# A change to a kernel

A Trainium2 kernel in raw Bass. Each change is traced through the code before it is run; then its result is given, and at the end why.

## The inputs

From the reference program:

~~~python
kernel_name = 'mk_metaformer_d1_conv_nchw512_r4_e4b340'
~~~

The reference program's inputs, by name, type and shape:

~~~text
x: float32 [16, 128, 32, 32]
L0_conv_Wq: float32 [8, 128, 16]
L0_conv_Wk: float32 [8, 128, 16]
L0_conv_Wv: float32 [8, 128, 16]
L0_conv_Wproj: float32 [128, 128]
L0_conv_bproj: float32 [128]
L0_ffn_w_gating: float32 [128, 16]
L0_ffn_w1: float32 [16, 128, 512]
L0_ffn_w2: float32 [16, 512, 128]
~~~

## The kernel

This version passes the check below. Parts that the changes do not touch are left out, as marked.

~~~python
from contextlib import ExitStack
import concourse.bass as bass
from concourse import mybir
FP32 = mybir.dt.float32
F32R = mybir.dt.float32r
BF16 = mybir.dt.bfloat16
I32 = mybir.dt.int32
ALU = mybir.AluOpType
ACT = mybir.ActivationFunctionType
AX = mybir.AxisListType
P = 128
B, C, T = 16, 128, 1024
H, D = 8, 16
HG = 4
G = H // HG
TB = T // P
HALF = T // 2
SCALE = 1.0 / float(D) ** 0.5
LN1_EPS, LN2_EPS = 1e-6, 1e-5
STAGES = G * 2
UNITS = TB * HG
SLOTS = STAGES * UNITS
LEAD = 46
MSLOT = 26
RING = 3
PRING = 16
NORMS = 14
BUSY = (3, 4, 5, 6, 7, 18, 19, 20, 21)
WEIGH_AT = [(0, None)] * UNITS
for _n in range(-1, UNITS // 4 - 1):
    for _part in range(2):
        WEIGH_AT[(4 * _n + 5 if _n else 7) + (1 if _n == 0 else 2) * _part] = (_n, _part)
Q_PART = (0, 0, 1)
K_PART = (0, 1, 0)
STACK = 16 * len(Q_PART)
MPARTS = 2
SIDES = 2
LAYERS = HG // SIDES
SIDE = P // SIDES
MROWS = MPARTS * HG
E = 16
HID = 512
HC = HID // P
CAP = T * 2 * 2 // E
GATE_EPS = 1e-9
REG = B * T + P
ROWW = C + 4
SKIP = 1 << 20
BLOCKS = 2 * B * T // P + E
XR = 8
WR = 4
WLEAD = 2
TAB_STEPS = 15
ROUTE_A, ROUTE_B = 23, 30
def wait(eng, sem, value):
    if isinstance(value, int) and value <= 0:
        return
    eng.wait_ge(sem, value)
def wait_apart(eng, passed, sem, value):
    wait(eng, sem, value)
    if not isinstance(value, int):
        eng.sem_inc(passed, 1)
def ring_free(n):
    return n - RING + 1 if n % SLOTS >= SLOTS % RING else n - SLOTS % RING + 1
def norms_before(b, s):
    return NORMS * b + (-4, 0, 3, 6, 10)[s + 1]
def metaformer(nc, x, wq, wk, wv, wproj, bproj, wgate, w1, w2, out):
    ctx = ExitStack()
    with ctx:
        def sb(name, shape, dt=FP32):
            return ctx.enter_context(nc.sbuf_tensor("sb_" + name, shape, dt))
        def sem(name):
            return ctx.enter_context(nc.semaphore(name))
        x_v = x.rearrange("b c h w -> b c (h w)")
        out_v = out.rearrange("b c h w -> b c (h w)")
        sorted_rows = nc.dram_tensor("sorted_rows", (E * REG + P, ROWW), FP32, kind="Internal").ap()
        expert_out = nc.dram_tensor("expert_out", (2 * B * T, C), FP32, kind="Internal").ap()
        w2_dram = nc.dram_tensor("w2_dram", (E, HID, C), FP32, kind="Internal").ap()
        table_dram = nc.dram_tensor("table_dram", (2, 3 * P), I32, kind="Internal").ap()
        arena_a = sb("arena_a", [P, PRING * HALF])
        probs = arena_a[:, :].rearrange("p (u t) -> p u t", u=PRING)
# ... lines 82 to 86 left out
        stacks_f = arena_b[:, :].bitcast(FP32).rearrange("p (o g l t) -> p o g l t", o=2, g=G, l=LAYERS)
# ... lines 88 to 95 left out
        def cut(n):
            nonlocal at
            at += n
            return arena_c[:, at - n:at]
# ... lines 100 to 113 left out
        v_pad = arena_d[:, :].rearrange("p (j h d) -> p j h d", j=TB, h=H)
# ... lines 115 to 138 left out
        before = counts[:, 0:TB * 3 * E].rearrange("p (j m e) -> p j m e", j=TB, m=3)
# ... lines 140 to 171 left out
        banks = ctx.enter_context(nc.psum_tensor("banks", [P, 8, HALF], FP32))
        ps_score, ps_max = banks[:, 0:RING], banks[:, RING:2 * RING]
        ps_pv, misc = banks[:, 6], banks[:, 7]
# ... lines 175 to 177 left out
        key_rows = sem("key_rows")
# ... lines 179 to 195 left out
        v_placed = sem("v_placed")
# ... lines 197 to 203 left out
        scores_ready = sem("scores_ready")
        exp_done = sem("exp_done")
        pv_done = sem("pv_done")
        norm_steps = sem("norm_steps")
# ... lines 208 to 249 left out
        y_summed = sem("y_summed")
        yt_psum = sem("yt_psum")
        out_ready = sem("out_ready")
        out_stored = [sem(f"out_stored{s}") for s in range(2)]
        gp_passed = sem("gp_passed")
        sp_passed = sem("sp_passed")
        dve_passed = sem("dve_passed")
        SETUP = 19
        SETUP_IDENT = 2
        KEY_ROWS = SIDES
        WEIGHTS = (2 + 1 + H + 1 + 1) * 16
        STACKED = 2 * len(Q_PART) * SIDES * 16
        block = ctx.enter_context(nc.Block())
        @block.sync
        def _(sp):
            def load_x(b):
                wait_apart(sp, sp_passed, xt_psum, 2 * b)
                sp.dma_start(x_in[:, :], x_v[b] if isinstance(b, int) else x_v[bass.ds(b, 1)].rearrange(
                    "a c t -> (a c) t")).then_inc(x_loaded, 16)
            def load_res(b):
                wait_apart(sp, sp_passed, x1_stored, 16 * b)
                wait_apart(sp, sp_passed, lg_psum, b)
                wait_apart(sp, sp_passed, tt_psum, 2 * b)
                sp.dma_start(res[:, :], x_v[b] if isinstance(b, int) else x_v[bass.ds(b, 1)].rearrange(
                    "a c t -> (a c) t")).then_inc(res_loaded, 16)
            def stack(b, g):
                wait_apart(sp, sp_passed, scores_ready, SLOTS * (b - 1) + 2 * UNITS * (g + 1))
                for o, part in ((0, Q_PART), (1, K_PART)):
                    wait_apart(sp, sp_passed, qk_parts, 8 * b + 4 * (o + 1))
                    for r, level in enumerate(part):
                        for s in range(SIDES):
                            to, of = SIDE * s + 16 * r, 64 * g + 32 * s
                            sp.dma_start(stacks_f[to:to + 16, o, g, :, :],
                                         parts[of:of + 32, o, level, :]).then_inc(stacked[g], 16)
            def load_m(b, s):
                g, half = s % STAGES // 2, s % 2
                wait_apart(sp, sp_passed, m_copied, STAGES * b + s + 1)
                for side in range(SIDES):
                    to = SIDE * side + STACK
                    sp.dma_start(stacks_f[to:to + MPARTS, 0, g, :, half * HALF:(half + 1) * HALF],
                                 m_row[MPARTS * LAYERS * side:MPARTS * LAYERS * (side + 1), :]).then_inc(m_loaded, 16)
            def store_x1(b):
                wait_apart(sp, sp_passed, x1_ready, 2 * (b + 1))
                dst = x1_all[:, b, :] if isinstance(b, int) else x1_all[:, bass.ds(b, 1), :].rearrange(
                    "p a t -> p (a t)")
                sp.dma_start(dst, x1[:, :]).then_inc(x1_stored, 16)
            sp.dma_start(x_in[:, :], x_v[0]).then_inc(x_loaded, 16)
            for o, w in ((0, wq), (1, wk)):
# ... lines 298 to 302 left out
                q = 32 * (h % HG) + D * (h // HG)
                sp.dma_start(wp_sb[q:q + D, :], wproj[h * D:(h + 1) * D, :]).then_inc(weights_in, 16)
            sp.dma_start(w2_dram.rearrange("e (c p) d -> (e c) (p d)", p=P),
                         w2.rearrange("e (c p) d -> (e c) (p d)", p=P)).then_inc(w2_copied_out, 16)
            sp.wait_ge(key_rows, KEY_ROWS)
            stack(0, 0)
            load_x(1)
            load_m(0, 0)
            def batch(b, first, last):
                stack(b, 1)
                if not first:
                    store_x1(b - 1)
                load_m(b, 1)
                if not last:
                    wait_apart(sp, sp_passed, xt_psum, 2 * (b + 2))
                    if not (isinstance(b, int) and b + 2 >= B):
                        load_x(b + 2)
                load_m(b, 2)
                if not last:
                    stack(b + 1, 0)
                load_res(b)
                load_m(b, 3)
                if not last:
                    load_m(b, 4)
# ... lines 327 to 330 left out
            batch(B - 1, False, True)
            sp.wait_ge(pv_done, 32 * B)
            sp.wait_ge(scattered, 256 * (B - 1))
            sp.dma_start(w1_all, w1.rearrange("e d h -> d e h")).then_inc(w1_loaded, 16)
# ... lines 335 to 340 left out
            def pad_half(half):
                sp.reg_load(pad_regs, pad_place[0:1, half * E // 2:(half + 1) * E // 2])
                for reg in pad_regs:
                    row = sp.snap(reg, min_val=0, max_val=E * REG)
                    sp.dma_start(sorted_rows[bass.ds(row, P), :], pad_row[:, :]).then_inc(pads_written, 16)
# ... lines 346 to 357 left out
            def load_block(r, s):
                i = XR * r + s
                row = sp.value_load(table[0:1, 1, i:i + 1] if isinstance(i, int) else table[0:1, 1, bass.ds(i, 1)],
                                    min_val=0, max_val=E * REG)
                wait_apart(sp, sp_passed, y_scaled, i - XR + 1)
                wait_apart(sp, sp_passed, dest_copied, i - XR + 1)
                sp.dma_start(blk_in[:, s, :], sorted_rows[bass.ds(row, P), :]).then_inc(blk_loaded[s], 16)
            for s in range(XR):
# ... lines 366 to 371 left out
            def load_y(r, s):
                b = 2 * r + s
                wait_apart(sp, sp_passed, yt_psum, 2 * (b - 1))
                for k in range(2):
                    sp.dma_start(y_in[:, s, k], expert_out[bass.ds(k * B * T + b * T, T), :].rearrange(
                        "(j p) d -> p j d", p=P)).then_inc(y_loaded[s], 16)
            def store_out(r, s):
                b = 2 * r + s
                wait_apart(sp, sp_passed, out_ready, 2 * (b + 1))
                sp.dma_start(out_v[bass.ds(b, 1)].rearrange("a c t -> (a c) t"), o_buf[:, s, :]).then_inc(
                    out_stored[s], 16)
# ... lines 383 to 393 left out
        def _(gp):
            n = 0
            def step(inst):
                nonlocal n
                n += 1
                inst.then_inc(setup, 1)
            def eye(view, pattern, cm, base_, op, fill):
                gp.wait_ge(setup, n)
                step(nc.gpsimd.affine_select(out=view, in_=view, compare_op=op, fill=fill, base=base_,
                                             pattern=pattern, channel_multiplier=cm))
# ... lines 404 to 419 left out
            gp.wait_ge(setup, n)
            for pattern, start, cm, num in (
                ([[0, TB], [-1, E]], E, 0, TB * E), ([[REG, E]], 0, 0, E),
                ([[P, TB], [B * T, 2]], 0, 1, TB * 2), ([[0, 1]], 0, 1, 1), ([[1, 3]], 0, 3, 3),
            ):
                step(nc.gpsimd.iota(iota_i[:, at_i:at_i + num], pattern=pattern, base=start, channel_multiplier=cm))
                at_i += num
            assert n == SETUP, n
            gp.wait_ge(setup, n)
            nc.gpsimd.memset(stacks_f[SIDE + 32:2 * SIDE, 1, :, :, :], 1.0).then_inc(key_rows, 1)
            gp.wait_ge(key_rows, KEY_ROWS)
            def ln_factors(b, which, eps, stats_done, done):
                wait_apart(gp, gp_passed, stats_done, 16 * (b + 1))
                nc.gpsimd.tensor_scalar(ln_var[:, which, :], mean_var[:, which, :, 1], 1.0, eps,
                                        ALU.mult, ALU.add).then_inc(done, 1)
                nc.gpsimd.tensor_scalar(neg_mean[:, which, :], mean_var[:, which, :, 0], -1.0, 0.0,
                                        ALU.mult, ALU.add).then_inc(done, 1)
                wait_apart(gp, gp_passed, done, 3 * b + 2)
                nc.gpsimd.tensor_tensor(out=rstd[:, which, :], in0=ln_var[:, which, :], in1=neg_half[:, :],
                                        op=ALU.pow).then_inc(done, 1)
                wait_apart(gp, gp_passed, done, 3 * b + 3)
            def normalise_x(b):
                ln_factors(b, 0, LN1_EPS, ln1_stats, ln1_scale)
                for j in range(TB):
                    nc.gpsimd.tensor_scalar(xt[:, j, :], xt[:, j, :], neg_mean[:, 0, j:j + 1], rstd[:, 0, j:j + 1],
                                            ALU.add, ALU.mult).then_inc(xt_normed, 1)
            def split_qk(b, i):
                o, half = i // 2, i % 2
                cols = slice(half * HALF, (half + 1) * HALF)
                wait_apart(gp, gp_passed, qk_copied, 4 * b + i + 1)
                nc.gpsimd.tensor_scalar(parts_r[:, o, 0, cols], parts[:, o, 1, cols], 1.0, 0.0, ALU.mult,
                                        ALU.add).then_inc(qk_parts, 1)
                wait_apart(gp, gp_passed, qk_parts, 8 * b + 2 * i + 1)
                nc.gpsimd.tensor_tensor(out=parts_r[:, o, 1, cols], in0=parts[:, o, 1, cols],
                                        in1=parts[:, o, 0, cols], op=ALU.subtract).then_inc(qk_parts, 1)
            def place_v(b, g):
                wait_apart(gp, gp_passed, v_copied, 2 * (b + 1))
                wait_apart(gp, gp_passed, pv_done, 32 * b - 32 + 16 * (g + 1))
                nc.gpsimd.tensor_scalar(v_pad[:, :, HG * g:HG * g + HG, 0:D], v_st[:, :, HG * g:HG * g + HG, :],
                                        1.0, 0.0, ALU.mult, ALU.add).then_inc(v_placed, 1)
            def add_bias(b):
                wait_apart(gp, gp_passed, res_loaded, 16 * (b + 1))
                r3 = res[:, :].rearrange("p (j c) -> p j c", j=TB)
                nc.gpsimd.tensor_tensor(out=r3, in0=r3, in1=bias[:, :].unsqueeze(1).to_broadcast([P, TB, C]),
                                        op=ALU.add).then_inc(res_ready, 1)
            def normalise_tokens(b):
                ln_factors(b, 1, LN2_EPS, ln2_stats, ln2_scale)
                wait_apart(gp, gp_passed, scattered, 256 * b)
                for j in range(TB):
                    nc.gpsimd.tensor_scalar(rows[:, 0, j, 0:C], tok[:, j, :], neg_mean[:, 1, j:j + 1],
                                            rstd[:, 1, j:j + 1], ALU.add, ALU.mult).then_inc(rows_normed, 1)
            def fold(out, tile, op, step, after):
                n, src = E // 2, tile
                while n:
                    dst = folds[:, :, 0:n] if n > 1 else out.unsqueeze(2)
                    step(nc.gpsimd.tensor_tensor(out=dst, in0=src[:, :, 0:n], in1=src[:, :, n:2 * n], op=op))
                    src = folds
                    if n > 1:
                        after()
                    n //= 2
            def place_rows(b):
                count = [0]
                def step(inst):
                    inst.then_inc(route_b, 1)
                    count[0] += 1
                def after():
                    wait_apart(gp, gp_passed, route_b, ROUTE_B * b + count[0])
                def over(t):
                    return t.unsqueeze(1).to_broadcast([P, TB, E])
# ... lines 489 to 532 left out
            def scatter(b, k):
                wait_apart(gp, gp_passed, routed, b + 1)
                wait_apart(gp, gp_passed, rows_copied, 2 * (b + 1))
                for j in range(TB):
                    nc.gpsimd.indirect_dma_start(
                        out=sorted_rows[:, :], out_offset=bass.IndirectOffsetOnAxis(ap=place[:, k, j:j + 1], axis=0),
                        in_=rows[:, k, j, :], in_offset=None).then_inc(scattered, 16)
            gp.wait_ge(weights_in, WEIGHTS)
            normalise_x(0)
            place_v(0, 0)
            def batch(b, first, last):
                place_v(b, 1)
                if not last:
                    normalise_x(b + 1)
                if not last:
                    split_qk(b + 1, 0)
                if not first:
                    normalise_tokens(b - 1)
                if not last:
                    for i in range(1, 4):
                        split_qk(b + 1, i)
                    place_v(b + 1, 0)
                add_bias(b)
                if not first:
                    place_rows(b - 1)
                    scatter(b - 1, 0)
                    scatter(b - 1, 1)
# ... lines 560 to 567 left out
            def scatter_y(r, s):
                wait_apart(gp, gp_passed, y_scaled, XR * r + s + 1)
                wait_apart(gp, gp_passed, dest_copied, XR * r + s + 1)
                nc.gpsimd.indirect_dma_start(
                    out=expert_out[:, :], out_offset=bass.IndirectOffsetOnAxis(ap=blk_dest[:, s % WR:s % WR + 1], axis=0),
                    in_=blk_y[:, s % WR, :], in_offset=None, bounds_check=2 * B * T - 1,
                    oob_is_err=False).then_inc(y_stored[s % WR], 16)
# ... lines 575 to 578 left out
        def _(act):
            def exp_unit(b, u):
                wait(act, scores_ready, SLOTS * b + u + 1)
                if u % 4 == 0:
                    wait(act, pv_done, 32 * b + (u - PRING) // 4 + 1)
                nc.scalar.activation(probs[:, u % PRING, :], ps_score[:, u % RING, :], ACT.Exp,
                                     scale=SCALE).then_inc(exp_done, 1)
            def copy_xt(b, half):
                wait(act, xt_psum, 2 * b + half + 1)
                wait(act, v_psum, 2 * b)
                nc.scalar.activation(xt[:, 4 * half:4 * half + 4, :],
                                     misc[:, :].rearrange("p (j c) -> p j c", j=4), ACT.Copy).then_inc(xt_copied, 1)
            def copy_qk(b, i):
                o, half = i // 2, i % 2
                wait(act, qk_psum, 4 * b + i + 1)
                if i == 0:
                    for g in range(G):
                        wait(act, stacked[g], STACKED * b)
                nc.scalar.activation(parts[:, o, 1, half * HALF:(half + 1) * HALF], misc[:, :],
                                     ACT.Copy).then_inc(qk_copied, 1)
            def copy_v(b, half):
                wait(act, v_psum, 2 * b + half + 1)
                wait(act, v_placed, 2 * b)
                nc.scalar.activation(v_st[:, 4 * half:4 * half + 4, :, :].rearrange("p j h d -> p j (h d)"),
                                     misc[:, :].rearrange("p (j n) -> p j n", j=4), ACT.Copy).then_inc(v_copied, 1)
            def copy_m(b, s):
                k = STAGES * b + s
                wait(act, m_psum, k + 1)
                wait(act, m_loaded, 16 * SIDES * k)
                nc.scalar.activation(m_row[0:MROWS, :], misc[0:MROWS, :], ACT.Copy).then_inc(m_copied, 1)
            def copy_tokens(b, half):
                wait(act, tt_psum, 2 * b + half + 1)
                wait(act, rows_normed, TB * b)
                nc.scalar.activation(tok[:, 4 * half:4 * half + 4, :],
                                     misc[:, :].rearrange("p (j c) -> p j c", j=4), ACT.Copy).then_inc(tok_copied, 1)
            def gate_exponentials(b):
                wait(act, gate_shifted, b + 1)
                nc.scalar.activation(tmp[:, :, :], gat[:, :, :], ACT.Exp).then_inc(gate_exp, 1)
            def copy_rows(b, half):
                wait(act, rows_normed, TB * (b + 1))
                wait(act, scattered, 256 * b)
                js = slice(4 * half, 4 * half + 4)
                nc.scalar.activation(rows[:, 1, js, 0:C], rows[:, 0, js, 0:C], ACT.Copy).then_inc(rows_copied, 1)
            def copy_counts(b):
                wait(act, cs_psum, b + 1)
                wait(act, routed, b)
                nc.scalar.activation(counts[:, :], misc[:, 0:TB * 3 * E + 3 * E], ACT.Copy).then_inc(cs_taken, 1)
# ... lines 626 to 632 left out
            def batch(b, first, last):
                for u in range(SLOTS):
                    exp_unit(b, u)
                    if not last:
                        if u == 2:
                            copy_xt(b + 1, 0)
                        if u == 6:
                            copy_xt(b + 1, 1)
                        if u == 29:
                            copy_qk(b + 1, 0)
                        if u == 42:
                            copy_qk(b + 1, 1)
                        if u == 45:
                            copy_qk(b + 1, 2)
                        if u == 49:
                            copy_qk(b + 1, 3)
                        if u == 52:
                            copy_v(b + 1, 0)
                        if u == 55:
                            copy_v(b + 1, 1)
                    if not first:
                        if u == 23:
                            copy_tokens(b - 1, 0)
                        if u == 25:
                            copy_tokens(b - 1, 1)
                        if u == 41:
                            gate_exponentials(b - 1)
                        if u in (76, 80):
                            copy_rows(b - 1, (u - 76) // 4)
                        if u == 101:
                            copy_counts(b - 1)
                    if u % UNITS == MSLOT + 1 and not (last and u > 96):
                        copy_m(b, u // UNITS + 1)
# ... lines 666 to 675 left out
            def copy_block(r, s):
                i = XR * r + s
                wait(act, blk_tr, i + 1)
                wait(act, hid_psum, i - 1)
                nc.scalar.activation(blk_xt[:, s % 2, :], ps_xt[:, s % 2, 0:P], ACT.Copy).then_inc(blk_tr_copied, 1)
            def block_relu(r, s):
                i = XR * r + s
                wait(act, hid_psum, i + 1)
                wait(act, y_psum, i - 1)
                nc.scalar.activation(hid[:, s % 2, :], ps_h[:, s % 2, :], ACT.Relu).then_inc(hid_done, 1)
# ... lines 686 to 698 left out
        def _(dve):
            def take_max(b, m):
                s, u = m // UNITS, m % UNITS
                side, kh, tl = u % SIDES, u // SIDES % 2, u // (2 * SIDES)
                at = (tl * SIDES + side) * 2 + kh
                wait(dve, max_ready, SLOTS * b + m + 1)
                nc.vector.tensor_reduce(out=m_red[:, s % 2, at:at + 1], in_=ps_max[:, m % SLOTS % RING, :], axis=AX.X,
                                        op=ALU.max).then_inc(max_taken, 1)
            def row_maxima(b, s):
                k = STAGES * b + s
                wait(dve, max_taken, UNITS * (k + 1))
                wait(dve, m_split, 2 * (k - 1))
                nc.vector.tensor_reduce(out=m_neg[:, s % 2, :],
                                        in_=m_red[:, s % 2, :].rearrange("p (n s) -> p n s", s=2),
                                        axis=AX.X, op=ALU.max, negate=True).then_inc(m_ready, 1)
            def split_m(b, s, step):
                k = STAGES * b + s
                neg = m_neg[:, s % 2, :].rearrange("p (l t s) -> p t s l", l=LAYERS, t=HG)
                wait(dve, m_split, 2 * k + step)
                if step == 0:
                    wait(dve, m_ready, k + 1)
                    wait(dve, m_psum, k)
                    nc.vector.tensor_copy(m_parts[:, :, :, 0, :], neg).then_inc(m_split, 1)
                if step == 1:
                    nc.vector.tensor_tensor(out=m_parts[:, :, :, 1, :], in0=neg, in1=m_parts_f[:, :, :, 0, :],
                                            op=ALU.subtract).then_inc(m_split, 1)
            def divide(b, s, step):
                k = STAGES * b + s
                g, half = s % STAGES // 2, s % 2
                wait(dve, norm_steps, norms_before(b, s) + step)
                if step == 0:
                    wait(dve, pv_done, 8 * (k + 1))
                    nc.vector.transpose(o_t[:, :, :].rearrange("p n d -> p (n d)"), ps_pv[:, :]).then_inc(norm_steps, 1)
                if step == 1:
                    nc.vector.reciprocal(o_rec[:, :], o_t[:, :, D]).then_inc(norm_steps, 1)
                if step == 2:
                    nc.vector.tensor_tensor(out=o_n[:, half, :, D * g:D * (g + 1)], in0=o_t[:, :, 0:D],
                                            in1=o_rec[:, :].unsqueeze(2).to_broadcast([P, HALF // 32, D]),
                                            op=ALU.mult).then_inc(norm_steps, 1)
                if step == 3 and g == G - 1:
                    wait(dve, pj_psum, 2 * b if s >= 0 else 2 * (b - 1))
                    nc.vector.transpose(att[:, half * HALF:(half + 1) * HALF],
                                        o_n[:, half, :, :].rearrange("p n d -> p (n d)")).then_inc(norm_steps, 1)
            def norm_stats(b, which, copied, done, j):
                src = xt if which == 0 else tok
                wait(dve, copied, 2 * b + j // 4 + 1)
                nc.vector.bn_stats(stats[:, which, j, :], src[:, j, :]).then_inc(done, 1)
            def norm_means(b, which, done):
                wait_apart(dve, dve_passed, done, 16 * b + TB)
                for j in range(TB):
                    nc.vector.bn_aggr(mean_var[:, which, j, :], stats[:, which, j:j + 1, :]).then_inc(done, 1)
            def add_residual(b, half):
                cols = slice(half * HALF, (half + 1) * HALF)
                wait(dve, pj_psum, 2 * b + half + 1)
                wait(dve, res_ready, b + 1)
                nc.vector.tensor_tensor(out=x1[:, cols], in0=misc[:, :], in1=res[:, cols],
                                        op=ALU.add).then_inc(x1_ready, 1)
            def wide(t, n=E):
                return t.unsqueeze(2).to_broadcast([P, TB, n])
            def choose(b):
                count = [0]
                def step(inst):
                    inst.then_inc(route_a, 1)
                    count[0] += 1
                def after():
                    wait(dve, route_a, ROUTE_A * b + count[0])
# ... lines 765 to 776 left out
                def step(inst):
                    inst.then_inc(route_a, 1)
                    count[0] += 1
                def after():
                    wait(dve, route_a, ROUTE_A * b + count[0])
# ... lines 782 to 833 left out
                yield
                after()
                step(nc.vector.tensor_scalar(small[:, 7, :], small[:, 7, :], GATE_EPS, None, ALU.add))
                yield
                after()
                step(nc.vector.reciprocal(small[:, 7, :], small[:, 7, :]))
                yield
                after()
                assert count[0] == ROUTE_A, count
            nc.vector.memset(stacks_f[32:SIDE, 1, :, :, :], 1.0).then_inc(key_rows, 1)
            for j in range(TB):
                norm_stats(0, 0, xt_copied, ln1_stats, j)
            norm_means(0, 0, ln1_stats)
            dve.wait_ge(setup, SETUP)
            at_i = 0
            for dst, num in ((e_rev[:, :, :].rearrange("p j e -> p (j e)"), TB * E), (reg_base[:, :], E),
                             (dest_f[:, :, :].rearrange("p j k -> p (j k)"), TB * 2), (part_no[:, :], 1),
                             (blk_no[:, :], 3)):
                nc.vector.tensor_copy(dst, iota_i[:, at_i:at_i + num]).then_inc(setup_v, 1)
# ... lines 853 to 855 left out
            for o in range(2):
                for g in range(G):
                    nc.vector.tensor_copy(
                        wq_r[:, o, 64 * g:64 * g + 64].rearrange("c (s d l) -> c s d l", s=SIDES, d=D),
                        wq_in[:, o, HG * g:HG * g + HG, :].rearrange("c (l s) d -> c s d l", s=SIDES)).then_inc(
                        setup_v, 1)
            dve.wait_ge(wg_mean, 1)
            nc.vector.tensor_tensor(out=wg_c[:, :], in0=misc[:, 0:E], in1=wg_sb[:, :],
                                    op=ALU.subtract).then_inc(setup_v, 1)
            dve.wait_ge(setup_v, 11)
            nc.vector.tensor_scalar(wg_c[:, :], wg_c[:, :], -1.0, None, ALU.mult).then_inc(setup_v, 1)
            for i in range(4):
                o, half = i // 2, i % 2
                cols = slice(half * HALF, (half + 1) * HALF)
                dve.wait_ge(qk_copied, i + 1)
                nc.vector.tensor_copy(parts_r[:, o, 0, cols], parts[:, o, 1, cols]).then_inc(qk_parts, 1)
                dve.wait_ge(qk_parts, 2 * i + 1)
                nc.vector.tensor_tensor(out=parts_r[:, o, 1, cols], in0=parts[:, o, 1, cols], in1=parts[:, o, 0, cols],
                                        op=ALU.subtract).then_inc(qk_parts, 1)
            for m in range(LEAD):
# ... lines 876 to 878 left out
                if 0 < m - UNITS < 3:
                    split_m(0, 0, m - UNITS - 1)
            def batch(b, first, last):
                for u in range(SLOTS):
                    m = u + LEAD
                    if not (last and m >= SLOTS):
                        take_max(b, m)
                    if m % UNITS == 0 and not (last and m > SLOTS):
                        row_maxima(b, m // UNITS - 1)
                    if 0 < m % UNITS < 3 and not (last and m > SLOTS + 4):
                        split_m(b, m // UNITS - 1, m % UNITS - 1)
                    if 4 <= u % UNITS < 8 and not (first and u < UNITS):
                        divide(b, u // UNITS - 1, u % UNITS - 4)
                    if not last:
                        if 8 <= u < 16:
                            norm_stats(b + 1, 0, xt_copied, ln1_stats, u - 8)
                        if u == 17:
                            norm_means(b + 1, 0, ln1_stats)
                    if not first:
                        if u == 13:
                            add_residual(b - 1, 0)
                        if u == 17:
                            add_residual(b - 1, 1)
                        if 24 <= u < 32:
                            norm_stats(b - 1, 1, tok_copied, ln2_stats, u - 24)
                        if u == 32:
                            norm_means(b - 1, 1, ln2_stats)
                        if u == 38:
                            choose(b - 1)
                        if u == 44:
                            choice = choose_experts(b - 1)
                        if u >= 44 and u % 2 and u % UNITS not in BUSY:
                            next(choice, None)
# ... lines 912 to 925 left out
            dve.wait_ge(routed, B)
            nc.vector.tensor_scalar(pad_place[:, :], base[:, :], part_no[:, 0:1], None, ALU.add).then_inc(pads_ready, 1)
            tabs = 0
            def tab(inst):
                nonlocal tabs
                tabs += 1
                inst.then_inc(tab_steps, 1)
                dve.wait_ge(tab_steps, tabs)
# ... lines 934 to 937 left out
            def three(t):
                return t.unsqueeze(1).to_broadcast([P, 3, E])
# ... lines 940 to 962 left out
            def experts_of(i):
                dve.reg_load(e_regs, table[0:1, 0, i:i + XR] if isinstance(i, int) else table[0:1, 0, bass.ds(i, XR)])
                return [dve.snap(reg, min_val=0, max_val=E - 1) for reg in e_regs]
            def copy_weights(i, s, e):
                wait(dve, hid_psum, i - WR + 1)
                nc.vector.tensor_copy(w1_blk[:, s % WR, :], w1_all[:, bass.ds(e, 1), :].rearrange(
                    "p a h -> p (a h)")).then_inc(w1_copied, 1)
                wait(dve, y_psum, i - WR + 1)
                nc.vector.tensor_copy(w2_blk[:, s % WR, :], w2_all[:, bass.ds(e, 1), :, :].rearrange(
                    "p a c d -> p (a c d)")).then_inc(w2_copied, 1)
            def scale_y(r, s):
                i = XR * r + s
                wait(dve, y_stored[s % WR], 16 * (XR // WR * r + s // WR))
                wait(dve, blk_loaded[s], 16 * (r + 1))
                nc.vector.tensor_copy(blk_dest[:, s % WR:s % WR + 1], blk_in[:, s, C:C + 1].bitcast(I32)).then_inc(dest_copied, 1)
                wait(dve, y_psum, i + 1)
                nc.vector.tensor_scalar(blk_y[:, s % WR, :], ps_o[:, s % 2, 0:P], blk_in[:, s, C + 1:C + 2], None,
                                        ALU.mult).then_inc(y_scaled, 1)
            def blocks(r, count):
                experts = experts_of(XR * r + WLEAD)
                for s in range(XR):
                    if s < count:
                        copy_weights(XR * r + s + WLEAD, s + WLEAD, experts[s])
                    scale_y(r, s)
# ... lines 987 to 993 left out
            def sum_y(r, s):
                b = 2 * r + s
                wait(dve, y_loaded[s], 32 * (r + 1))
                nc.vector.tensor_tensor(out=y_in[:, s, 0], in0=y_in[:, s, 0], in1=y_in[:, s, 1],
                                        op=ALU.add).then_inc(y_summed, 1)
            def add_x1(r, s):
                b = 2 * r + s
                wait(dve, out_stored[s], 16 * r)
                for half in range(2):
                    cols = slice(half * HALF, (half + 1) * HALF)
                    wait(dve, yt_psum, 2 * b + half + 1)
                    res_b = (x1_all[:, b, cols] if isinstance(b, int) else x1_all[:, bass.ds(b, 1), cols].rearrange(
                        "p a t -> p (a t)"))
                    nc.vector.tensor_tensor(out=o_buf[:, s, cols], in0=ps_y[:, s, half, :], in1=res_b,
                                            op=ALU.add).then_inc(out_ready, 1)
            dve.wait_ge(x1_stored, 16 * B)
            def image_pair(r):
                sum_y(r, 1)
                add_x1(r, 0)
                sum_y(r + 1, 0)
                add_x1(r, 1)
# ... lines 1015 to 1023 left out
        def _(pe):
            freed = [None]
            def misc_free(sem_, value):
                if freed[0] is not None:
                    pe.wait_ge(*freed[0])
                freed[0] = (sem_, value)
            def transpose_x(b, half):
                misc_free(xt_copied, 2 * b + half + 1)
                wait(pe, x_loaded, 16 * (b + 1))
                for j in range(4):
                    last = nc.tensor.transpose(misc[:, j * P:(j + 1) * P],
                                               x_in[:, (4 * half + j) * P:(4 * half + j + 1) * P], ident[:, :])
                last.then_inc(xt_psum, 1)
            def project_qk(b, i):
                o, half = i // 2, i % 2
                misc_free(qk_copied, 4 * b + i + 1)
                wait(pe, xt_normed, TB * (b + 1))
                nc.tensor.matmul(misc[:, :], wq_r[:, o, :], xt[:, 4 * half:4 * half + 4, :], start=True,
                                 stop=True).then_inc(qk_psum, 1)
            def project_v(b, half):
                misc_free(v_copied, 2 * b + half + 1)
                for j in range(4):
                    last = nc.tensor.matmul(misc[:, j * P:(j + 1) * P], xt[:, 4 * half + j, :], wv_sb[:, :, :],
                                            start=True, stop=True)
                last.then_inc(v_psum, 1)
            def max_unit(b, m):
                s, u = m // UNITS, m % UNITS
                bb = b + s // STAGES
                g, half = s % STAGES // 2, s % 2
                side, kh, t, l = u % SIDES, u // SIDES % 2, u // (2 * SIDES) % 4, u // (8 * SIDES)
                rows_of = slice(SIDE * side, SIDE * side + STACK)
                if u == 0 and half == 0:
                    wait(pe, stacked[g], STACKED * (bb + 1))
                wait(pe, max_taken, SLOTS * b + ring_free(m))
                nc.tensor.matmul(ps_max[:, m % SLOTS % RING, :],
                                 qs[rows_of, g, l, half * HALF + t * P:half * HALF + (t + 1) * P],
                                 ks[rows_of, g, l, kh * HALF:(kh + 1) * HALF], start=True,
                                 stop=True).then_inc(max_ready, 1)
            def rows_of_maxima(b, s):
                k = STAGES * b + s
                misc_free(m_copied, k + 1)
                wait(pe, m_split, 2 * (k + 1))
                for t in range(4):
                    last = nc.tensor.transpose(misc[0:MROWS, t * P:(t + 1) * P],
                                               m_parts_f[:, t, :, :, :].rearrange("p s a l -> p (s a l)"), ident[:, :])
                last.then_inc(m_psum, 1)
            def score_unit(b, u):
                s = u // UNITS
                g, half = s // 2, s % 2
                i, h = u % UNITS // HG, u % HG
                l, side = h // SIDES, h % SIDES
                rows_of = slice(SIDE * side, SIDE * side + STACK + MPARTS)
                if u % UNITS == 0:
                    wait(pe, m_loaded, 16 * SIDES * (STAGES * b + s + 1))
                wait(pe, exp_done, SLOTS * b + ring_free(u))
                nc.tensor.matmul(ps_score[:, u % RING, :], ks[rows_of, g, l, i * P:(i + 1) * P],
                                 qs[rows_of, g, l, half * HALF:(half + 1) * HALF], start=True,
                                 stop=True).then_inc(scores_ready, 1)
            def weigh(b, n, part):
                s, i = n // 8, n % 8
                g = s % STAGES // 2
                bb = b + s // STAGES
                if part == 0:
                    if i == 0:
                        wait(pe, norm_steps, norms_before(b, s - 1) + 1)
                        wait(pe, v_placed, 2 * bb + g + 1)
                    wait(pe, exp_done, SLOTS * b + 4 * n + 4)
                cols = slice(part * HALF // 2, (part + 1) * HALF // 2)
                for h in range(HG):
                    last = nc.tensor.matmul(ps_pv[32 * h:32 * h + 32, cols], v_pad[:, i, HG * g + h, :],
                                            probs[:, (4 * n + h) % PRING, cols], start=(i == 0 and part == 0),
                                            stop=(i == TB - 1), skip_group_check=True)
                if part:
                    last.then_inc(pv_done, 1)
            def project_out(b, half):
                misc_free(x1_ready, 2 * b + half + 1)
                wait(pe, norm_steps, NORMS * (b + 1))
                for j in range(4):
                    last = nc.tensor.matmul(misc[:, j * P:(j + 1) * P], att[:, (4 * half + j) * P:(4 * half + j + 1) * P],
                                            wp_sb[:, :], start=True, stop=True)
                last.then_inc(pj_psum, 1)
            def transpose_tokens(b, half):
                misc_free(tok_copied, 2 * b + half + 1)
                wait(pe, x1_ready, 2 * b + half + 1)
                for j in range(4):
                    last = nc.tensor.transpose(misc[:, j * P:(j + 1) * P],
                                               x1[:, (4 * half + j) * P:(4 * half + j + 1) * P], ident[:, :])
                last.then_inc(tt_psum, 1)
            def logits(b):
                misc_free(lg_taken, b + 1)
                for j in range(TB):
                    last = nc.tensor.matmul(misc[:, j * E:(j + 1) * E], x1[:, j * P:(j + 1) * P], wg_c[:, :],
                                            start=True, stop=True)
                last.then_inc(lg_psum, 1)
# ... lines 1118 to 1134 left out
            misc_free(setup_v, 12)
            nc.tensor.matmul(misc[:, 0:E], mean_m[:, :], wg_sb[:, :], start=True, stop=True).then_inc(wg_mean, 1)
            for i in range(4):
                project_qk(0, i)
            project_v(0, 0)
            project_v(0, 1)
            for m in range(LEAD):
                max_unit(0, m)
                if m == 37:
                    rows_of_maxima(0, 0)
            def batch(b, first, last):
                freed[0] = (m_copied, STAGES * b + 1)
                for u in range(SLOTS):
                    if u % 2 == 0:
                        if not (last and u + LEAD >= SLOTS):
                            max_unit(b, u + LEAD)
                        score_unit(b, u)
                    else:
                        score_unit(b, u)
                        if not (last and u + LEAD >= SLOTS):
                            max_unit(b, u + LEAD)
                    n, part = WEIGH_AT[u % UNITS]
                    if part is not None and not (first and u // UNITS * 8 + n < 0):
                        weigh(b, u // UNITS * 8 + n, part)
                    if not last:
                        if u == 1:
                            transpose_x(b + 1, 0)
                        if u == 5:
                            transpose_x(b + 1, 1)
                        if u == 29:
                            project_qk(b + 1, 0)
                        if u == 41:
                            project_qk(b + 1, 1)
                        if u == 44:
                            project_qk(b + 1, 2)
                        if u == 48:
                            project_qk(b + 1, 3)
                        if u == 51:
                            project_v(b + 1, 0)
                        if u == 54:
                            project_v(b + 1, 1)
                    if not first:
                        if u == 13:
                            project_out(b - 1, 0)
                        if u == 17:
                            project_out(b - 1, 1)
                        if u == 22:
                            transpose_tokens(b - 1, 0)
                        if u == 24:
                            transpose_tokens(b - 1, 1)
                        if u == 36:
                            logits(b - 1)
                        if u == 100:
                            count_tokens(b - 1)
                    if u % UNITS == MSLOT and not (last and u > 96):
                        rows_of_maxima(b, u // UNITS + 1)
            batch(0, True, False)
            nc.disable_value_cache = True
            with pe.Fori(1, B - 1) as b:
                batch(b, False, False)
            nc.disable_value_cache = False
            batch(B - 1, False, True)
            weigh(B, -1, 0)
            weigh(B, -1, 1)
            project_out(B - 1, 0)
            project_out(B - 1, 1)
            transpose_tokens(B - 1, 0)
            transpose_tokens(B - 1, 1)
            logits(B - 1)
            count_tokens(B - 1)
            def transpose_block(r, s):
                i = XR * r + s
                wait(pe, blk_loaded[s % XR], 16 * (r + s // XR + 1))
                wait(pe, blk_tr_copied, i - 1)
                nc.tensor.transpose(ps_xt[:, s % 2, 0:P], blk_in[:, s % XR, 0:C], ident[:, :]).then_inc(blk_tr, 1)
            def hidden(r, s):
                i = XR * r + s
                wait(pe, blk_tr_copied, i + 1)
                wait(pe, w1_copied, i + 1)
                wait(pe, hid_done, i - 1)
                for c in range(HC):
                    last = nc.tensor.matmul(ps_h[:, s % 2, c * P:(c + 1) * P], w1_blk[:, s % WR, c * P:(c + 1) * P],
                                            blk_xt[:, s % 2, :], start=True, stop=True)
                last.then_inc(hid_psum, 1)
            def outputs(i, s):
                wait(pe, hid_done, i + 1)
                wait(pe, w2_copied, i + 1)
                wait(pe, y_scaled, i - 1)
                for c in range(HC):
                    last = nc.tensor.matmul(ps_o[:, s % 2, 0:P], hid[:, s % 2, c * P:(c + 1) * P],
                                            w2_blk[:, s % WR, c * P:(c + 1) * P], start=(c == 0), stop=(c == HC - 1))
                last.then_inc(y_psum, 1)
            def block_steps(r, s, first, last):
                if not last:
                    transpose_block(r, s + 1)
                hidden(r, s)
                if not first:
                    outputs(XR * r + s - 1, s - 1)
# ... lines 1233 to 1242 left out
            def transpose_y(r, s):
                b = 2 * r + s
                wait(pe, y_summed, b + 1)
                wait(pe, out_ready, 2 * (b - 1))
                for j in range(TB):
                    last = nc.tensor.transpose(ps_y[:, s, j // 4, j % 4 * P:(j % 4 + 1) * P], y_in[:, s, 0, j, :],
                                               ident[:, :])
                    if j % 4 == 3:
                        last.then_inc(yt_psum, 1)
# ... lines 1252 to 1257 left out
_INS = ['x', 'L0_conv_Wq', 'L0_conv_Wk', 'L0_conv_Wv', 'L0_conv_Wproj', 'L0_conv_bproj', 'L0_ffn_w_gating',
        'L0_ffn_w1', 'L0_ffn_w2']
_OUTS = [((16, 128, 32, 32), 'float32')]
def kernel(**inputs):
# ... lines 1262 to 1267 left out
    for name in _INS:
        a = _np.ascontiguousarray(inputs[name])
        arrays[f"in_{name}_dram"] = a
        args.append(nc.dram_tensor(f"in_{name}_dram", a.shape, _mybir.dt.from_np(a.dtype), kind="ExternalInput").ap())
    for i, (shape, dtype) in enumerate(_OUTS):
        dt = _mybir.dt.from_np(_np.dtype(dtype))
        args.append(nc.dram_tensor(f"out_{i}_dram", shape, dt, kind="ExternalOutput").ap())
# ... lines 1275 to 1279 left out
~~~

## The check

Each version is built for the chip and then run in the instruction-level simulator with its race detector on. The run must end, and the outputs must be finite and agree with the reference within bounds. A version can fail by a data race, a semaphore race, a deadlock, NaN or inf, wrong values, a read of memory that it has not written, or a refusal by the build. The simulator fills memory that was never written with NaN and refuses most reads of bytes that still belong to an earlier tile.

## Change 1, to the kernel above

~~~diff
--- before.py
+++ after.py
@@ -20,16 +20,15 @@
 STAGES = G * 2
 UNITS = TB * HG
 SLOTS = STAGES * UNITS
-LEAD = 46
-MSLOT = 26
+LEAD = 45
+MSLOT = 24
 RING = 3
 PRING = 16
 NORMS = 14
 BUSY = (3, 4, 5, 6, 7, 18, 19, 20, 21)
-WEIGH_AT = [(0, None)] * UNITS
+WEIGH_AT = [None] * UNITS
 for _n in range(-1, UNITS // 4 - 1):
-    for _part in range(2):
-        WEIGH_AT[(4 * _n + 5 if _n else 7) + (1 if _n == 0 else 2) * _part] = (_n, _part)
+    WEIGH_AT[4 * _n + 6 if _n else 7] = _n
 Q_PART = (0, 0, 1)
 K_PART = (0, 1, 0)
 STACK = 16 * len(Q_PART)
@@ -38,6 +37,7 @@
 LAYERS = HG // SIDES
 SIDE = P // SIDES
 MROWS = MPARTS * HG
+MAX_ROWS = SIDE - MPARTS
 E = 16
 HID = 512
 HC = HID // P
@@ -256,7 +256,7 @@
         dve_passed = sem("dve_passed")
         SETUP = 19
         SETUP_IDENT = 2
-        KEY_ROWS = SIDES
+        KEY_ROWS = 2 * SIDES
         WEIGHTS = (2 + 1 + H + 1 + 1) * 16
         STACKED = 2 * len(Q_PART) * SIDES * 16
         block = ctx.enter_context(nc.Block())
@@ -272,8 +272,8 @@
                 wait_apart(sp, sp_passed, tt_psum, 2 * b)
                 sp.dma_start(res[:, :], x_v[b] if isinstance(b, int) else x_v[bass.ds(b, 1)].rearrange(
                     "a c t -> (a c) t")).then_inc(res_loaded, 16)
-            def stack(b, g):
-                wait_apart(sp, sp_passed, scores_ready, SLOTS * (b - 1) + 2 * UNITS * (g + 1))
+            def stack(b, g, late=0):
+                wait_apart(sp, sp_passed, scores_ready, SLOTS * (b - 1) + (2 * UNITS if g == 0 else SLOTS + late))
                 for o, part in ((0, Q_PART), (1, K_PART)):
                     wait_apart(sp, sp_passed, qk_parts, 8 * b + 4 * (o + 1))
                     for r, level in enumerate(part):
@@ -285,7 +285,7 @@
                 g, half = s % STAGES // 2, s % 2
                 wait_apart(sp, sp_passed, m_copied, STAGES * b + s + 1)
                 for side in range(SIDES):
-                    to = SIDE * side + STACK
+                    to = SIDE * side + MAX_ROWS
                     sp.dma_start(stacks_f[to:to + MPARTS, 0, g, :, half * HALF:(half + 1) * HALF],
                                  m_row[MPARTS * LAYERS * side:MPARTS * LAYERS * (side + 1), :]).then_inc(m_loaded, 16)
             def store_x1(b):
@@ -309,7 +309,7 @@
             load_x(1)
             load_m(0, 0)
             def batch(b, first, last):
-                stack(b, 1)
+                stack(b, 1, 0 if first else 4)
                 if not first:
                     store_x1(b - 1)
                 load_m(b, 1)
@@ -426,6 +426,7 @@
                 at_i += num
             assert n == SETUP, n
             gp.wait_ge(setup, n)
+            nc.gpsimd.memset(stacks_f[SIDE + 32:2 * SIDE, 0, :, :, :], 0.0).then_inc(key_rows, 1)
             nc.gpsimd.memset(stacks_f[SIDE + 32:2 * SIDE, 1, :, :, :], 1.0).then_inc(key_rows, 1)
             gp.wait_ge(key_rows, KEY_ROWS)
             def ln_factors(b, which, eps, stats_done, done):
@@ -651,9 +652,9 @@
                         if u == 55:
                             copy_v(b + 1, 1)
                     if not first:
+                        if u == 21:
+                            copy_tokens(b - 1, 0)
                         if u == 23:
-                            copy_tokens(b - 1, 0)
-                        if u == 25:
                             copy_tokens(b - 1, 1)
                         if u == 41:
                             gate_exponentials(b - 1)
@@ -840,6 +841,7 @@
                 yield
                 after()
                 assert count[0] == ROUTE_A, count
+            nc.vector.memset(stacks_f[32:SIDE, 0, :, :, :], 0.0).then_inc(key_rows, 1)
             nc.vector.memset(stacks_f[32:SIDE, 1, :, :, :], 1.0).then_inc(key_rows, 1)
             for j in range(TB):
                 norm_stats(0, 0, xt_copied, ln1_stats, j)
@@ -1051,7 +1053,7 @@
                 bb = b + s // STAGES
                 g, half = s % STAGES // 2, s % 2
                 side, kh, t, l = u % SIDES, u // SIDES % 2, u // (2 * SIDES) % 4, u // (8 * SIDES)
-                rows_of = slice(SIDE * side, SIDE * side + STACK)
+                rows_of = slice(SIDE * side, SIDE * side + MAX_ROWS)
                 if u == 0 and half == 0:
                     wait(pe, stacked[g], STACKED * (bb + 1))
                 wait(pe, max_taken, SLOTS * b + ring_free(m))
@@ -1072,29 +1074,26 @@
                 g, half = s // 2, s % 2
                 i, h = u % UNITS // HG, u % HG
                 l, side = h // SIDES, h % SIDES
-                rows_of = slice(SIDE * side, SIDE * side + STACK + MPARTS)
+                rows_of = slice(SIDE * side, SIDE * (side + 1))
                 if u % UNITS == 0:
                     wait(pe, m_loaded, 16 * SIDES * (STAGES * b + s + 1))
                 wait(pe, exp_done, SLOTS * b + ring_free(u))
                 nc.tensor.matmul(ps_score[:, u % RING, :], ks[rows_of, g, l, i * P:(i + 1) * P],
                                  qs[rows_of, g, l, half * HALF:(half + 1) * HALF], start=True,
                                  stop=True).then_inc(scores_ready, 1)
-            def weigh(b, n, part):
+            def weigh(b, n):
                 s, i = n // 8, n % 8
                 g = s % STAGES // 2
                 bb = b + s // STAGES
-                if part == 0:
-                    if i == 0:
-                        wait(pe, norm_steps, norms_before(b, s - 1) + 1)
-                        wait(pe, v_placed, 2 * bb + g + 1)
-                    wait(pe, exp_done, SLOTS * b + 4 * n + 4)
-                cols = slice(part * HALF // 2, (part + 1) * HALF // 2)
+                if i == 0:
+                    wait(pe, norm_steps, norms_before(b, s - 1) + 1)
+                    wait(pe, v_placed, 2 * bb + g + 1)
+                wait(pe, exp_done, SLOTS * b + 4 * n + 4)
                 for h in range(HG):
-                    last = nc.tensor.matmul(ps_pv[32 * h:32 * h + 32, cols], v_pad[:, i, HG * g + h, :],
-                                            probs[:, (4 * n + h) % PRING, cols], start=(i == 0 and part == 0),
-                                            stop=(i == TB - 1), skip_group_check=True)
-                if part:
-                    last.then_inc(pv_done, 1)
+                    last = nc.tensor.matmul(ps_pv[32 * h:32 * h + 32, :], v_pad[:, i, HG * g + h, :],
+                                            probs[:, (4 * n + h) % PRING, :], start=(i == 0), stop=(i == TB - 1),
+                                            skip_group_check=True)
+                last.then_inc(pv_done, 1)
             def project_out(b, half):
                 misc_free(x1_ready, 2 * b + half + 1)
                 wait(pe, norm_steps, NORMS * (b + 1))
@@ -1145,17 +1144,12 @@
             def batch(b, first, last):
                 freed[0] = (m_copied, STAGES * b + 1)
                 for u in range(SLOTS):
-                    if u % 2 == 0:
-                        if not (last and u + LEAD >= SLOTS):
-                            max_unit(b, u + LEAD)
-                        score_unit(b, u)
-                    else:
-                        score_unit(b, u)
-                        if not (last and u + LEAD >= SLOTS):
-                            max_unit(b, u + LEAD)
-                    n, part = WEIGH_AT[u % UNITS]
-                    if part is not None and not (first and u // UNITS * 8 + n < 0):
-                        weigh(b, u // UNITS * 8 + n, part)
+                    score_unit(b, u)
+                    if not (last and u + LEAD >= SLOTS):
+                        max_unit(b, u + LEAD)
+                    n = WEIGH_AT[u % UNITS]
+                    if n is not None and not (first and u // UNITS * 8 + n < 0):
+                        weigh(b, u // UNITS * 8 + n)
                     if not last:
                         if u == 1:
                             transpose_x(b + 1, 0)
@@ -1178,9 +1172,9 @@
                             project_out(b - 1, 0)
                         if u == 17:
                             project_out(b - 1, 1)
+                        if u == 20:
+                            transpose_tokens(b - 1, 0)
                         if u == 22:
-                            transpose_tokens(b - 1, 0)
-                        if u == 24:
                             transpose_tokens(b - 1, 1)
                         if u == 36:
                             logits(b - 1)
@@ -1194,8 +1188,7 @@
                 batch(b, False, False)
             nc.disable_value_cache = False
             batch(B - 1, False, True)
-            weigh(B, -1, 0)
-            weigh(B, -1, 1)
+            weigh(B, -1)
             project_out(B - 1, 0)
             project_out(B - 1, 1)
             transpose_tokens(B - 1, 0)
~~~

### Trace

1. The hunks in order.
   - LEAD 46→45, MSLOT 26→24, and WEIGH_AT holds one n per entry.
   - MAX_ROWS = 62 is added.
   - KEY_ROWS 2→4.
   - `stack` takes `late` and changes its scores_ready wait. `load_m` targets row 62 of each side.
   - sp's batch calls `stack(b, 1, 0 if first else 4)`.
   - GpSimd and VectorE each gain a zero memset of stacks_f o=0.
   - ACT copy_tokens moves to u=21 and 23.
   - max_unit reads 62 rows and score_unit reads 64.
   - weigh is unsplit (bank 6, pv_done).
   - PE always issues score before max. transpose_tokens moves to u=20 and 22. The tail calls `weigh(B, -1)`.

2. WEIGH_AT: `_n` runs -1..6 and gives indices 2, 7, 10, 14, 18, 22, 26, 30, with no collision. n=7 of a stage is n=-1 of the next, at u%32=2. The first batch skips n=-1 at u=2, and at u=34 n is 8-1=7. Each stage gives 8 pv_done increments, so 32 per batch, and the tail call supplies the last. The total 32*B matches `sp.wait_ge(pv_done, 32 * B)`.

3. Can weigh deadlock against exp? weigh n waits exp_done 4n+4.
   - n=0 runs at u=7 and needs exp 0..3. n=1 at u=10 needs exp 0..7, and scores 0..10 are already issued.
   - ACT's exp_unit 16 waits for pv_done 1 (u=7), exp_unit 32 for 5 (n=4, u=22), and exp_unit 48 for 9 (n=8, u=39). PE blocks on an exp only three scores on, so each weigh is issued first.
   - In the next batch exp_unit 12 waits for 32b, supplied at u=2.
   This closes.

4. weigh data. Each head writes `ps_pv[32 * h:32 * h + 32, :]`, 512 fp32 = 2048 bytes, exactly one bank, in its own quadrant. `start=(i == 0)` clears that bank × quadrant once, as the Trainium skill's PSUM page describes, and the next seven add over the same columns. Does the i=0 write meet DVE's transpose out of bank 6? `wait(pe, norm_steps, norms_before(b, s - 1) + 1)` waits for divide step 0, and that step waits for pv_done 8*(k+1). With s=1, pv_done 8 comes at u=34, the transpose sits at DVE u=36, and the next write is at u=39. The pv_done increment sits on the last matmul, and matmuls complete in program order by the TensorE page. The four reads of probs are covered by the same increment before exp overwrites the slots.

5. LEAD 45. PE's prologue issues m=0..44 and includes m=37 for rows_of_maxima(0,0). The batch continues at m=45. DVE uses the same LEAD. DVE lines 876 to 878 are left out; the printed `0 < m - UNITS < 3` places the splits at m=33 and 34. In a batch, m=64 falls at u=19 (row_maxima), with splits at u=20 and 21. All three are in BUSY, and BUSY is untouched, so the number of `next(choice)` calls is too. In the last batch, m=128 at u=83 still reduces stage 3, splits follow at 129 and 130, and take_max stops at 127, matching PE.

6. MSLOT 24. rows_of_maxima(b,1) at PE u=24 waits for m_split 4 (in b=0), produced at DVE u=21 after take_max(66). PE has issued max 69 by then. Next u=56 (s=2) against DVE u=53, and u=120 (s=4) against u=117. split step 0 at DVE u=52 waits for m_psum 2, given at PE u=24. ACT copies at u=25, 57, 89, 121. Its m_loaded wait at u=57 is 64, fed by load_m(0,1) after the copy at u=25. In the last batch both engines skip u>96, so stages 1..3 remain.

7. Is misc (bank 7) still handed over in order? PE order in a middle batch: 1, 5, 13, 17, 20, 22, 24, 29, 36, 41, 44, 48, 51, 54, 56, 88, 100, 120.
   - The transpose at 20 waits for x1_ready from DVE u=17, whose project_out was issued at PE u=17.
   - The transpose at 22 waits for tok_copied from ACT u=21.
   - The row transpose at 24 waits for ACT u=23, needing only scores through 23.
   - The one at 56 waits for v_copied from ACT u=55.
   - The next batch begins with `(m_copied, STAGES * b + 1)`, which is exactly the copy for u=120.
   Every use stays behind its reader.

8. Tokens copied earlier: copy_tokens(b-1,0) waits for rows_normed 8*(b-1), so the older tok is consumed. DVE's norm_stats at u=24..31 waits for tok_copied. PE's order against ACT matches: 20→21, 22→23.

9. Swapping score and max on PE. score u waits for exp_done about u-2, and max m for max_taken m-2. At even u a blocked score now also delays max. Could exp depend on that max? ACT waits for PE work of the same or earlier slots, for DMA rows, and for VectorE and GpSimd work. The stage rows for u=32 come from the u=24 transpose, which needs maxima through m=66, issued at u=21. Score 32 therefore does not depend on a later max. For u=0 of the next batch, rows come from u=120 with maxima through m=162 at u=117. No cycle.

10. stack with late. g=0 keeps 128(b-1)+64. g=1 in batch 0 gives -128+128=0 and is skipped; there is no previous reader. For b=1 the wait is 132: four scores into batch 1. Those read g=0 and need load_m(0,4), issued earlier on sp. The consumer is max m=64 at u=19, and copy_qk waits for stacked at ACT u=29; both come after u=3. Waiting for 132 covers all 128 old readers. For b=15 the value 1924 is reached likewise. stack(b+1,0) must land for m=128 at u=83. It follows load_m(b,2) (ACT u=57) and qk_parts from copies through u=49. Fine.

11. The new rows. Side 0 has 0..47 stacked, 48..61 new, and 62..63 maxima. Who writes 48..61? In q, the new zero memsets on partitions 32..63 and 96..127; in k, the existing ones memsets. Products are 0·1=0, so scores are unchanged. Maxima meet ones at 62 and 63. Both memsets are fp32 SBUF writes with starts 32 and 96, legal for engines that write SBUF, and no PSUM is touched.

12. Ordering of the memsets. They overlap the later DMA on rows 32..47 and 62..63. `sp.wait_ge(key_rows, KEY_ROWS)` now needs 4: two increments from DVE, two from GpSimd. All four must land, so no partial mix can satisfy it. GpSimd also waits for 4, and DVE issues its pair without a preceding wait in that stretch, so no cycle. PE reaches these bytes after `stacked[g]`, which follows sp's wait. Aliases of arena_b in lines 82 to 95 are left out, so an alias of its o=0 part during setup cannot be checked.

13. Does load_m race with max_unit? max reads rows 0..61, load_m writes 62..63; disjoint. A score of the previous batch for the same half finished before the m_copied that sp waits for, because ACT copies after later exps. A score of the new stage waits for `m_loaded` 32*(k+1). K=62 and K=64 fit from partitions 0 and 64.

14. Weighing: every consumer found has its count. The riskiest new access is PE reading q rows 48..61, closed by the zero memsets plus KEY_ROWS=4 before the first stack DMA. The remaining doubt is the hidden arena layout. The forecast is a pass.

Verdict before the run: it passes the check (chance of passing: 88 in 100).

### Result

The version passed the check.

## Why change 1 passed

A near version deadlocked:

~~~text
DeadlockException: Deadlock detected!
simulate(): machine quiescent with 8 timeline(s) still parked — deadlock:
  Core 0: PE waits for ACT, ACT waits for PE.
  The program has branches, so an instruction said to be still to come may never run.
  Core 0: PE is stuck at I-10144 (FusedRegOps, just before kernel.py:1069): tok_copied (Sem137) is 1 and must be >= 2. ACT I-2189 (Activation, kernel.py:613) adds 1 on each pass of its loop, and ACT is stuck in that loop at I-2200; 5 more instructions would add to it.
[cut]
~~~

From that version to this one:

~~~diff
--- before.py
+++ after.py
@@ -653,7 +653,7 @@
                             copy_v(b + 1, 1)
                     if not first:
+                        if u == 21:
+                            copy_tokens(b - 1, 0)
                         if u == 23:
-                            copy_tokens(b - 1, 0)
-                        if u == 25:
                             copy_tokens(b - 1, 1)
                         if u == 41:
@@ -1173,7 +1173,7 @@
                         if u == 17:
                             project_out(b - 1, 1)
+                        if u == 20:
+                            transpose_tokens(b - 1, 0)
                         if u == 22:
-                            transpose_tokens(b - 1, 0)
-                        if u == 24:
                             transpose_tokens(b - 1, 1)
                         if u == 36:
~~~

A tight place, and the one where the near version fails, is the handover of bank 7 (`misc`) at PE slot 24, where `MSLOT = 24` now puts `rows_of_maxima`. Its `misc_free` waits for the last registered reader, the second `copy_tokens`. Here PE runs `transpose_tokens(b - 1, 1)` at `u == 22`, and ACT copies at `u == 23`, after `exp_unit(b, 23)`. That needs scores through 23, all issued before PE blocks at 24, so the wait can be met.

The near version kept the transposes at 22 and 24 and the copies at 23 and 25, with the same `MSLOT`. At slot 24 of b=1, PE issues the second transpose and then waits for `tok_copied` 2, from `misc_free(tok_copied, 2 * b + half + 1)` with the argument 0 and half 1. ACT gives that count only after `exp_unit(b, 25)`, which needs `scores_ready` 128+26=154. PE has issued 128+25=153, and score 25 comes after the blocked wait. The message shows `tok_copied` at 1 where 2 is needed. ACT's stop at I-2200 is likely that exponential.

The deciding rule comes from the code: an in-order PE stream must not wait for an ACT copy placed behind a score that PE has yet to issue.

The trace in hindsight. The forecast was right. Step 7 decided it: it walked the users of `misc` in PE order and found that the row transpose at 24 waits for ACT u=23, "needing only scores through 23". Step 8 paired 20→21 and 22→23. Recounting the slots, `pv_done`, `m_split`, `m_loaded` and `stack` values gives the printed numbers; Step 14 ranked the q rows 48..61 as riskiest, while the near run shows that the bank handover at slot 24, with one slot to spare, was where a small change fails; the handovers at slots 22 and 56 have the same margin. Steps 5 and 12 rested partly on left-out lines: the prologue's maxima and the aliases of `arena_b`. The pass settles both doubts for the checker only; a chip run is not run.

To carry over. When a user of a shared PSUM bank is moved to an earlier slot, find the reader its free-wait names, and check that every score that reader's engine must first consume is issued by PE before the wait.
